# A change to a kernel

A Trainium2 kernel in raw Bass. Each change is traced through the code before it is run; then its result is given, and at the end why.

## The inputs

The reference program's inputs, by name, type and shape:

~~~text
x: float32 [6250, 128]
src: int32 [206250]
dst: int32 [206250]
edge_attr_16: float32 [206250, 16]
edge_attr_16_n2: float32 [206250, 16]
L0_gnn_weight: float32 [128, 128]
L0_gnn_bias: float32 [128]
L1_gnn_Wq: float32 [128, 64]
L1_gnn_Wang_k: float32 [128, 16]
L1_gnn_Wlin_k: float32 [128, 64]
L1_gnn_W1k: float32 [16, 64]
L1_gnn_b1k: float32 [64]
L1_gnn_W2k: float32 [64, 64]
L1_gnn_Wang_v: float32 [128, 16]
L1_gnn_Wlin_v: float32 [128, 128]
L1_gnn_W1v: float32 [16, 64]
L1_gnn_b1v: float32 [64]
L1_gnn_W2v: float32 [64, 128]
L1_gnn_Wdot: float32 [8, 8]
L1_gnn_Wout: float32 [128, 128]
~~~

## The kernel

This version passes the check below. Parts that the changes do not touch are left out, as marked.

~~~python
from contextlib import ExitStack
import numpy as np
import concourse.bass as bass
from concourse import mybir
F32 = mybir.dt.float32
BF16 = mybir.dt.bfloat16
F16 = mybir.dt.float16
I32 = mybir.dt.int32
F8 = mybir.dt.float8e4
FR = mybir.dt.float32r
U8 = mybir.dt.uint8
ALU = mybir.AluOpType
ACT = mybir.ActivationFunctionType
AX = mybir.AxisListType
P = 128
D = 128
DQ = 64
H = 8
EA = 16
HID = 64
GT = 4
GE = GT * P
HOPS = 5
ALPHA = 0.1
EPS = 1e-5
BIG = 2.0 ** 100
ROW = D + 2 * H
# ... lines 28 to 30 left out
WT = 8
# ... lines 32 to 35 left out
    held = eng.value_load(flag[0:1, 0:1], min_val=0, max_val=1)
# ... lines 37 to 39 left out
    held = {}
    def sem(name):
        if name not in held:
            held[name] = ctx.enter_context(nc.semaphore(name))
        return held[name]
# ... lines 45 to 63 left out
def program(nc, a, out):
    N = a["n_nodes"]
    NB = a["x"].shape[0] // P
    NP = NB * P
    TILES = a["src_cols"].shape[1]
    G = TILES // GT
# ... lines 70 to 73 left out
    parts = {kind: nc.dram_tensor(f"parts_{kind}", [2 * EA, G * GE], F32, kind="Internal").ap()
             for kind in ("sh", "ea")}
    x1_table = nc.dram_tensor("x1_table", [NP, D], F32, kind="Internal").ap()
    q_first = nc.dram_tensor("q_first", [G * GE + -(-NP // GE) * GE, DQ], F32, kind="Internal").ap()
    q_table = nc.dram_tensor("q_table", [NP, DQ], F32, kind="Internal").ap()
# ... lines 79 to 83 left out
    sums_table = nc.dram_tensor("sums_table", [G * GE, ROW], F32, kind="Internal").ap()
    next_table = nc.dram_tensor("next_table", [a["tile_dst"].shape[1], ROW], F32, kind="Internal").ap()
# ... lines 86 to 89 left out
    with ExitStack() as whole:
        def keep(name, shape, dt=F32):
            return whole.enter_context(nc.sbuf_tensor(name, shape, dt))
        ident = keep("ident", [P, P])
# ... lines 94 to 96 left out
        has_edges = keep("has_edges", [P, NB])
        x_res = keep("x_res", [P, NB, D])
        q_place = keep("q_place", [P, NB], I32)
        row_first = keep("row_first", [P, NB], I32)
        row_next = keep("row_next", [P, NB], I32)
# ... lines 102 to 105 left out
        spent = []
        find_crowded(nc, a, crowded, spent)
        sem = semaphores(nc, whole)
        build_by_lists(nc, sem, a, T_bytes, crowded, 0, same_row, ident, dinv, first_edge, last_edge, has_edges, NB, NP, G)
        build_adjacency(nc, sem, a, T_full, F32, parts, crowded, 1, q_first, same_row, ident, dinv, first_edge,
                        last_edge, has_edges, NB, NP, G, TRASH)
        locate_edges(nc, a, spent, ident, dinv, first_edge, last_edge, has_edges, by_place, dinv_s, src_s, fpos, q_place,
                     row_first, row_next, neg_table, keep_table, NB, G)
        with nc.sbuf_tensor("feats_hops", [P, NB, D], F32) as feats:
            propagate(nc, sem, a, T_bytes, crowded, 0, parts, q_first, ident, dinv_s, x_res, feats, by_block, NB, halves, G)
            propagate_full(nc, sem, a, as_matrix(T_full), crowded, 1, in_order["feats"], ident, dinv, x_res, feats, by_block, NB, halves)
# ... lines 117 to 126 stand in the diff
        def sb(name, shape, dt=F32):
            return ctx.enter_context(nc.sbuf_tensor("c_" + name, shape, dt))
        dst = sb("dst", [P, TILES], I32)
        later = sb("later", [P, TILES], I32)
# ... lines 131 to 137 left out
        spent.extend(held.num for held in (loaded, compared, joined))
        block = ctx.enter_context(nc.Block())
        @block.sync
        def _(sp):
            sp.dma_start(dst[:], a["dst"].rearrange("o (p t) -> (o p) t", p=P)).then_inc(loaded, 16)
            sp.dma_start(later[:], a["dst_later"].rearrange("o (p t) -> (o p) t", p=P)).then_inc(loaded, 16)
        @block.tensor
        def _(pe):
            pe.wait_ge(compared, 3)
            nc.tensor.matmul(over[:, 0:1], ones[:], most[:], start=True, stop=True).then_inc(joined, 1)
        @block.vector
        def _(dve):
            nc.vector.memset(ones[:], 1.0).then_inc(compared, 1)
            dve.wait_ge(loaded, 32)
            nc.vector.tensor_tensor(same[:], dst[:], later[:], ALU.is_equal).then_inc(compared, 1)
            dve.wait_ge(compared, 2)
            nc.vector.tensor_reduce(most[:], same[:], AX.X, ALU.max).then_inc(compared, 1)
            dve.wait_ge(joined, 1)
            nc.vector.tensor_scalar(crowded[:], over[:, 0:1], 0.5, None, ALU.is_gt).then_inc(compared, 1)
            dve.wait_ge(compared, 4)
def build_by_lists(nc, sem, a, T, flag, value, same_row, ident, dinv, first_edge, last_edge, has_edges, NB, NP, G):
    LO = NP // HI
# ... lines 160 to 162 left out
    BATCH = 32
    NBATCH = P // BATCH
    TILE = 8
    STAGE = 64
# ... lines 167 to 174 left out
    with ExitStack() as ctx:
        def sb(name, shape, kind=F32):
            return ctx.enter_context(nc.sbuf_tensor("lists_" + name, shape, kind))
# ... lines 178 to 199 left out
        rows = [sb(f"rows{s}", [P, 2, GE], I32) for s in range(2)]
# ... lines 201 to 214 left out
        staged = [sb(f"staged{s}", [P, STAGE // 2, LO], U8) for s in range(3)]
        deg = sb("deg", [P, NB])
        root = sb("root", [P, NB])
# ... lines 218 to 221 left out
        rows_ps = [ctx.enter_context(nc.psum_tensor(f"lists_rows_ps{r}", [P, 2, 512], F32)) for r in range(3)]
        turn_ps = [ctx.enter_context(nc.psum_tensor(f"lists_turn_ps{s}", [P, 512], F32)) for s in range(2)]
# ... lines 224 to 245 left out
        stored = [sem(f"stored{s}") for s in range(3)]
        fin = sem("fin")
        rooted = sem("rooted")
        block = ctx.enter_context(nc.Block())
# ... lines 250 to 360 left out
                def chain(ins):
                    done[0] += 1
                    ins.then_inc(dve_prep, 1)
                    dve.wait_ge(dve_prep, done[0])
# ... lines 365 to 476 left out
                def turn(m):
                    s = m % 2
                    pe.wait_ge(coded, m + 1)
                    if m >= 2:
                        pe.wait_ge(decoded, m - 1)
                    nc.tensor.transpose(turn_ps[s][:, 0:P], code[s][:].rearrange("p two e -> p (two e)"),
                                        ident[:]).then_inc(turned, 1)
# ... lines 484 to 521 left out
        def sb(name, shape, kind=F32):
            return ctx.enter_context(nc.sbuf_tensor(tag + name, shape, kind))
# ... lines 524 to 543 left out
        pause = sb("pause", [1, 1])
# ... lines 545 to 550 left out
        total = sb("total", [P, WT])
        whole = sb("whole", [P, WT], I32)
        part = sb("part", [P, WT])
# ... lines 554 to 565 left out
        before = sb("before", [P, NB])
        root = sb("root", [P, NB])
# ... lines 568 to 604 left out
        rooted = sem("rooted")
# ... lines 606 to 609 left out
        block = ctx.enter_context(nc.Block())
# ... lines 611 to 740 left out
                def chain(ins):
                    n_small[0] += 1
                    ins.then_inc(dve_prep, 1)
                    dve.wait_ge(dve_prep, n_small[0])
# ... lines 745 to 884 left out
    quads = [(b, min(4, NB - b)) for b in range(0, NB, 4)]
    NQ = len(quads)
# ... lines 887 to 893 left out
        def sb(name, shape, dt=F32):
            return ctx.enter_context(nc.sbuf_tensor(name, shape, dt))
# ... lines 896 to 907 left out
        x_in = sem("x_in")
# ... lines 909 to 923 left out
        scaled = sem("staged")
        summed = sem("summed")
        rounded = sem("part1")
        u_ready = sem("u_ready")
        block = ctx.enter_context(nc.Block())
# ... lines 929 to 1079 left out
        def _(pool):
            def body():
                nc.gpsimd.memset(zeros_q[:], 0.0).then_inc(zeros_set, 1)
            where(nc, pool, flag, value, body)
# ... lines 1084 to 1182 left out
    quads = [(b, min(4, NB - b)) for b in range(0, NB, 4)]
    NQ = len(quads)
    with ExitStack() as ctx:
        def sb(name, shape, dt=F32):
            return ctx.enter_context(nc.sbuf_tensor("full_" + name, shape, dt))
# ... lines 1188 to 1195 left out
        x_in = sem("x_in")
# ... lines 1197 to 1204 left out
        looped = sem("staged")
# ... lines 1206 to 1208 left out
        kept = sem("put_in_order")
        block = ctx.enter_context(nc.Block())
# ... lines 1211 to 1336 left out
def first_layer(nc, a, whole_sem, spent, NB, ident, x_res, feats, dinv, x1_table, q_out, q_place, q_table, G):
    Q = [(b, min(4, NB - b)) for b in range(0, NB, 4)]
    NQ = len(Q)
    with ExitStack() as ctx:
        def sb(name, shape, dt=F32):
            return ctx.enter_context(nc.sbuf_tensor(f"l0_{name}", shape, dt))
        def pair(name, shape):
            return [sb(f"{name}{s}", shape) for s in range(2)]
        def ps(name):
            return ctx.enter_context(nc.psum_tensor(f"l0_{name}", [P, 512], F32))
        def sem(name):
            held = ctx.enter_context(nc.semaphore(f"l0_{name}"))
            spent.append(held.num)
            return held
        w = sb("w", [D, D])
        eps = sb("eps", [P, 1])
        share = sb("share", [P, NB])
        bias_row = sb("bias_row", [P, D])
        f_t = pair("f_t", [D, 4, P])
        z = pair("z", [P, 4, D])
        stats = pair("stats", [P, 4, 6])
        mv = pair("mv", [P, 4, 2])
        sd = pair("sd", [P, 4])
        rs = pair("rs", [P, 4])
        x_t = pair("x_t", [D, 4, P])
        wq_t = sb("wq_t", [DQ, D])
        wdot = sb("wdot", [DQ, DQ])
        wqd = sb("wqd", [D, DQ])
        q_all = sb("q_all", [P, NB, DQ])
        middle = G // 2 * GE
        mid_dst = sb("mid_dst", [P, 1], I32)
# ... lines 1368 to 1370 left out
        mid_q = sb("mid_q", [P, DQ])
        f_ps = [ps("f_ps0"), ps("f_ps1")]
        y_ps = [ps("y_ps0"), ps("y_ps1")]
        x_ps = [ps("x_ps0"), ps("x_ps1")]
        q_ps = [ps("q_ps0"), ps("q_ps1")]
        w_in, wdot_clear, const, q_ready = sem("w_in"), sem("wdot_clear"), sem("const"), sem("q_ready")
        mid_in, mid_set, mid_stored = sem("mid_in"), sem("mid_set"), sem("mid_stored")
        mid_got = whole_sem("mid_got")
        shared, biased = sem("shared"), sem("biased")
        f_turned, f_copied, multiplied, summed = sem("f_turned"), sem("f_copied"), sem("multiplied"), sem("summed")
        measured, aggregated, rooted, inverted = sem("measured"), sem("aggregated"), sem("rooted"), sem("inverted")
        normalised, stored = sem("normalised"), sem("stored")
        x_turned, x_copied, q_done, q_kept, q_tabled = (sem("x_turned"), sem("x_copied"), sem("q_done"), sem("q_kept"),
                                                        sem("q_tabled"))
        q_scattered = whole_sem("q_scattered")
        block = ctx.enter_context(nc.Block())
# ... lines 1387 to 1429 left out
            def turn(q):
                if q >= 2:
                    pe.wait_ge(f_copied, q - 1)
                for j in range(Q[q][1]):
                    tr = nc.tensor.transpose(f_ps[q % 2][:, j * P:(j + 1) * P], feats[:, Q[q][0] + j, :], ident[:])
                tr.then_inc(f_turned, 1)
            def multiply(q):
                pe.wait_ge(f_copied, q + 1)
                if q >= 2:
                    pe.wait_ge(summed, q - 1)
                for j in range(Q[q][1]):
                    mm = nc.tensor.matmul(y_ps[q % 2][:, j * D:(j + 1) * D], f_t[q % 2][:, j, :], w[:], start=True, stop=True)
                mm.then_inc(multiplied, 1)
            def turn_x(q):
                pe.wait_ge(normalised, q + 1)
                if q >= 2:
                    pe.wait_ge(x_copied, q - 1)
                for j in range(Q[q][1]):
                    tr = nc.tensor.transpose(x_ps[q % 2][:, j * P:(j + 1) * P], x_res[:, Q[q][0] + j, :], ident[:])
                tr.then_inc(x_turned, 1)
# ... lines 1450 to 1473 left out
            def copy_f(q):
                act.wait_ge(f_turned, q + 1)
                if q >= 2:
                    act.wait_ge(multiplied, q - 1)
                nc.scalar.copy(f_t[q % 2][:, 0:Q[q][1], :], cols(f_ps[q % 2], q)).then_inc(f_copied, 1)
            def root(q):
                n = Q[q][1]
                act.wait_ge(aggregated, q + 1)
                nc.scalar.activation(sd[q % 2][:, 0:n], mv[q % 2][:, 0:n, 1], ACT.Sqrt, bias=eps[:, 0:1]).then_inc(rooted, 1)
            def copy_x(q):
                act.wait_ge(x_turned, q + 1)
                if q >= 2:
                    act.wait_ge(q_done, q)
                nc.scalar.copy(x_t[q % 2][:, 0:Q[q][1], :], cols(x_ps[q % 2], q)).then_inc(x_copied, 1)
            def keep_q(q):
                n = Q[q][1]
                act.wait_ge(q_done, q + 2)
                nc.scalar.copy(quad(q_all, q), q_ps[q % 2][:, 0:n * DQ].rearrange("p (j c) -> p j c", c=DQ)).then_inc(q_kept, 1)
# ... lines 1492 to 1505 left out
        def _(dve):
# ... lines 1507 to 1512 left out
            def measure(q):
# ... lines 1514 to 1518 left out
                for j in range(n):
                    last = nc.vector.scalar_tensor_tensor(
# ... lines 1521 to 1524 left out
                for j in range(n):
                    last = nc.vector.bn_stats(stats[s][:, j, :], z[s][:, j, :])
                last.then_inc(measured, 1)
                dve.wait_ge(measured, q + 1)
                for j in range(n):
                    last = nc.vector.bn_aggr(mv[s][:, j, :], stats[s][:, j, :])
                last.then_inc(aggregated, 1)
            def normalise(q):
# ... lines 1533 to 1537 left out
                for j in range(n):
                    last = nc.vector.tensor_scalar(x_res[:, b + j, :], z[s][:, j, :], mv[s][:, j, 0:1], rs[s][:, j:j + 1],
                                                   ALU.subtract, ALU.mult)
                last.then_inc(normalised, 1)
            for q in range(NQ + 1):
                if q < NQ:
                    measure(q)
                if q >= 1:
                    normalise(q - 1)
                if q == 1:
                    dve.wait_ge(mid_in, 16)
                    nc.vector.tensor_scalar(mid_low[:], mid_dst[:], P - 1, None, ALU.bitwise_and).then_inc(mid_set, 1)
                    nc.vector.tensor_scalar(mid_high[:], mid_dst[:], 7, None, ALU.logical_shift_right).then_inc(mid_set, 1)
                    dve.wait_ge(mid_set, 2)
# ... lines 1552 to 1800 stand in the diff
    C = a["chain_dst"].shape[1]
    B = a["tile_dst"].shape[1] // P
    with ExitStack() as ctx:
        def sb(name, shape, dt=F32):
            return ctx.enter_context(nc.sbuf_tensor(f"s_{name}", shape, dt))
# ... lines 1806 to 1822 left out
        turned = [ctx.enter_context(nc.psum_tensor(f"s_turned{c}", [P, 512], F32)) for c in range(4)]
# ... lines 1824 to 1833 left out
        steps = ctx.enter_context(nc.semaphore("s_steps"))
        small = ctx.enter_context(nc.semaphore("s_small"))
        kept = ctx.enter_context(nc.semaphore("s_kept"))
        stored = ctx.enter_context(nc.semaphore("s_stored"))
# ... lines 1838 to 1840 left out
        spent.extend(held.num for held in (tiles_in, chain_in, counted, steps, small, kept, stored, scanned, turn_done, copied, src_in,
                                              place_set, ordered_done, src_set, *out_done, *back_in))
        block = ctx.enter_context(nc.Block())
        quads = [(b, min(4, B - b)) for b in range(0, B, 4)]
# ... lines 1845 to 1863 left out
        def _(pool):
            nc.gpsimd.iota(iota_i[:], [[1, P]], base=0, channel_multiplier=0).then_inc(counted, 1)
# ... lines 1866 to 1877 left out
        def _(act):
            for n, into in enumerate((dinv_s, q_place)):
                act.wait_ge(ordered_done, n + 1)
                nc.scalar.copy(into[:], order_ps[n][:, 0:NB]).then_inc(copied, 1)
            for n, (b0, size) in enumerate(quads):
                act.wait_ge(turn_done, n + 1)
                nc.scalar.copy(fpos[:, b0 * P:(b0 + size) * P], turned[n][:, 0:size * P]).then_inc(copied, 1)
            act.wait_ge(copied, len(quads) + 2)
# ... lines 1886 to 1888 left out
            def chain(ins):
                done[0] += 1
                ins.then_inc(small, 1)
                dve.wait_ge(small, done[0])
# ... lines 1893 to 1943 left out
def edge_attention(nc, a, whole_sem, spent, parts, x1_table, src_ix, q_first, same_row, neg_table, keep_table, sums_table, ident,
                   fpos, G):
    N = G // 2
    BATCH = 4
    before = list(spent)
    spent.clear()
    NBATCH = -(-N // BATCH)
    LAG = 7
# ... lines 1952 to 1954 left out
    with ExitStack() as ctx:
        def sb(name, shape, dt=F32):
            return ctx.enter_context(nc.sbuf_tensor(f"e_{name}", shape, dt))
        def pair(name, shape, dt=F32):
            return [sb(f"{name}{s}", shape, dt) for s in range(2)]
        def sem(name):
            held = ctx.enter_context(nc.semaphore(f"e_{name}"))
            spent.append(held.num)
            return held
# ... lines 1964 to 1975 left out
        by_head = sb("by_head", [P, 2 * H])
# ... lines 1977 to 1984 left out
        x_t = pair("x_t", [P, 2, GE])
# ... lines 1986 to 1997 left out
        weight = sb("weight", [P, 2 * P])
# ... lines 1999 to 2009 left out
        w_in = sem("w_in")
# ... lines 2011 to 2013 left out
        const = sem("const")
# ... lines 2015 to 2021 left out
        stored = sems("stored")
# ... lines 2023 to 2030 left out
        block = ctx.enter_context(nc.Block())
        n_w = 16 * 12
        def group(i, g):
            return g * N + i
        def on(i):
            return 0 <= i < N
# ... lines 2037 to 2345 left out
        def _(dve):
# ... lines 2347 to 2432 left out
            for i in ITERATIONS:
# ... lines 2434 to 2441 left out
                if on(j):
                    finish_values(i, j)
                if chain_at(i) is not None:
                    find_most(chain_at(i))
                if chain_at(i - 1) is not None:
# ... lines 2447 to 2455 stand in the diff
    B = next_table.shape[0] // P
    W = B * P
    PART = HALF * GT
    with ExitStack() as ctx:
        def sb(name, shape, dt=F32):
# ... lines 2461 to 2466 stand in the diff
        start = sb("start", [P, TILES], I32)
        later = sb("later", [P, TILES], I32)
        link = sb("link", [P, TILES + 1])
        apart = sb("apart", [H, TILES + 1])
# ... lines 2471 to 2474 left out
        dens = sb("dens", [H, TILES])
        run_dens = sb("run_dens", [H, W])
        ones = sb("ones", [H, D])
# ... lines 2478 to 2500 stand in the diff
            return t[0:rows_, at:at + PART].rearrange("c (p t) -> c t p", t=GT)
        def by_part(ps, rows_):
            return ps[0:rows_, 0:PART].rearrange("c (t p) -> c t p", t=GT)
        @block.sync
        def _(sp):
            clear_spent(sp, spent)
            sp.dma_start(heads[0:HALF, :, :, :].rearrange("p h k r -> p h (k r)"),
                         sums_table.rearrange("(h p r) c -> p h (r c)", h=2, p=HALF)[:, :, 0:K * ROW]
# ... lines 2509 to 2518 stand in the diff
            nc.gpsimd.memset(sums[:, TILES:W], 0.0).then_inc(const, 1)
            nc.gpsimd.memset(run_dens[:, TILES:W], 0.0).then_inc(const, 1)
            nc.gpsimd.memset(most[:, TILES:W], -BIG).then_inc(const, 1)
            pool.wait_ge(const, 4)
            per = D // H
            nc.gpsimd.affine_select(out=spread[:], in_=ones[:], compare_op=ALU.is_ge, fill=0.0, base=0,
                                    pattern=[[1, D]], channel_multiplier=-per).then_inc(const, 1)
# ... lines 2526 to 2540 stand in the diff
            def turn(ps, n, c0, c1, done):
                g, half = sets[n]
                for t in range(GT):
                    tr = nc.tensor.transpose(ps[0:c1 - c0, t * HALF:(t + 1) * HALF],
                                             heads[0:HALF, half, g * GT + t, c0:c1], ident[0:HALF, 0:HALF])
                tr.then_inc(done, 1)
# ... lines 2547 to 2561 left out
            for c, src in enumerate((most, run_dens)):
                for b in range(B):
                    tr = nc.tensor.transpose(head_ps[c][:, b * H:(b + 1) * H], src[:, b * P:(b + 1) * P],
                                             ident[0:H, 0:H])
                tr.then_inc(back_heads, 1)
            pe.wait_ge(scaled, 4)
            for n, (b0, size) in enumerate(quads):
                for j in range(size):
# ... lines 2570 to 2575 stand in the diff
                act.wait_ge(dens_turned, n + 1)
                nc.scalar.copy(in_order(dens, H, n), by_part(head_ps[n], H)).then_inc(dens_kept, 1)
            for n in range(4):
                act.wait_ge(sums_turned, n + 1)
                nc.scalar.copy(in_order(sums, P, n), by_part(sum_ps[n], P)).then_inc(sums_kept, 1)
            act.wait_ge(steps, 3)
            nc.scalar.activation(top[:], drop[:], ACT.Exp).then_inc(fell, 1)
            for c in range(2):
                act.wait_ge(back_heads, c + 1)
                nc.scalar.copy(next_rows[:, :, D + c * H:D + (c + 1) * H],
                               head_ps[c][:, 0:B * H].rearrange("p (b h) -> p b h", h=H)).then_inc(rows_kept, 1)
            for n, (b0, size) in enumerate(quads):
# ... lines 2588 to 2596 stand in the diff
            nc.vector.tensor_tensor(link[:, 1:TILES + 1], start[:], later[:], ALU.is_equal).then_inc(flags, 1)
            nc.vector.memset(link[:, 0:1], 0.0).then_inc(flags, 1)
            dve.wait_ge(flags, 2)
# ... lines 2600 to 2619 left out
            for n in range(4):
                dve.wait_ge(spread_done, n + 1)
                at = slice(n * PART, (n + 1) * PART)
                nc.vector.tensor_tensor(sums[:, at], sum_ps[n][:, 0:PART], sums[:, at], ALU.mult).then_inc(steps, 1)
# ... lines 2624 to 2655 stand in the diff
    from concourse.bass_utils import run_bass_kernel_spmd as _run
    n_nodes, n_edges = inputs["x"].shape[0], inputs["src"].shape[0]
    np_rows = (n_nodes // P + 1) * P
    padded = -(-n_edges // (2 * WE)) * 2 * WE
    def rows(v, n):
        return np.concatenate([v, np.zeros((n - v.shape[0],) + v.shape[1:], v.dtype)])
    fill = np.full(padded - n_edges, n_nodes, np.int32)
    src = np.concatenate([np.asarray(inputs["src"], np.int32), fill])
    dst = np.concatenate([np.asarray(inputs["dst"], np.int32), fill])
# ... lines 2665 to 2712 left out
~~~

## The check

Each version is built for the chip and then run in the instruction-level simulator with its race detector on. The run must end, and the outputs must be finite and agree with the reference within bounds. A version can fail by a data race, a semaphore race, a deadlock, NaN or inf, wrong values, a read of memory that it has not written, or a refusal by the build. The simulator fills memory that was never written with NaN and refuses most reads of bytes that still belong to an earlier tile. The race detector takes semaphore waits and drains, with what follows from them, as order. Queue order serves between TensorE's matmuls and transposes, except in the row-tile case below; on another engine it does not order a compute instruction's write after an earlier compute instruction's read, whatever the distance. It also counts as data races, when nothing orders them, two engines on one PSUM bank and 32-partition quadrant, reads included; two matmuls from different row tiles of one tiling mode into one bank and quadrant; and two Pool instructions in which different Q7 cores both read or both write the same 16 partitions, the cores being counted from each operand's start partition. A wait on an engine's compute instruction covers its earlier compute instructions. Most reads of SBUF or PSUM bytes last written under another tensor's name are refused, padding included.

## Change 1, to the kernel above

~~~diff
--- before.py
+++ after.py
@@ -117,10 +117,7 @@
             first_layer(nc, a, sem, spent, NB, ident, x_res, feats, dinv_s, x1_table, q_first, q_place, q_table, G)
         edge_attention(nc, a, sem, spent, parts, x1_table, src_s, q_first, same_row, neg_table, keep_table, sums_table, ident,
                        fpos, G)
-        with nc.sbuf_tensor("feats_edges", [P, NB, D], F32) as feats:
-            attention_output(nc, a, sem, spent, sums_table, next_table, x1_table, ident, row_first, row_next, has_edges, x_res, feats,
-                             NB, G)
-            node_layer(nc, sem, spent, "l1", NB, N, ident, x_res, feats, a["Wout"], None, out, None, None, None, None, G)
+        last_layer(nc, a, sem, spent, sums_table, next_table, x1_table, ident, row_first, row_next, has_edges, x_res, out, NB, N, G)
 def find_crowded(nc, a, crowded, spent):
     TILES = a["dst"].shape[1] // P
     with ExitStack() as ctx:
@@ -1552,249 +1549,6 @@
                     nc.vector.scalar_tensor_tensor(out=mid_ix[:], in0=mid_low[:], scalar=float(NB), in1=mid_high[:],
                                                    op0=ALU.mult, op1=ALU.add).then_inc(mid_set, 1)
             dve.wait_ge(normalised, NQ)
-def node_layer(nc, whole_sem, spent, tag, NB, N, ident, x_res, feats, weight, bias, out, a, q_out, q_place, q_table, G):
-    with ExitStack() as ctx:
-        def sb(name, shape, dt=F32):
-            return ctx.enter_context(nc.sbuf_tensor(f"{tag}_{name}", shape, dt))
-        def pair(name, shape):
-            return [sb(f"{name}{s}", shape) for s in range(2)]
-        def ps(name):
-            return ctx.enter_context(nc.psum_tensor(f"{tag}_{name}", [P, 512], F32))
-        def sem(name):
-            held = ctx.enter_context(nc.semaphore(f"{tag}_{name}"))
-            spent.append(held.num)
-            return held
-        with_q = q_out is not None
-        w = sb("w", [D, D])
-        eps = sb("eps", [P, 1])
-        stage = pair("stage", [P, D])
-        f_t = pair("f_t", [D, P])
-        z = pair("z", [P, D])
-        stats = pair("stats", [P, 6])
-        mv = pair("mv", [P, 2])
-        sd = pair("sd", [P, 1])
-        rs = pair("rs", [P, 1])
-        normed = pair("normed", [P, D])
-        pause = sb("pause", [1, 1])
-        tps = [ps("tps0"), ps("tps1")]
-        yps = [ps("yps0"), ps("yps1")]
-        if bias is not None:
-            bias_row = sb("bias_row", [P, D])
-        if with_q:
-            x_t = pair("x_t", [D, P])
-            wq_t = sb("wq_t", [DQ, D])
-            wdot = sb("wdot", [DQ, DQ])
-            wqd = sb("wqd", [D, DQ])
-            q_all = sb("q_all", [P, NB, DQ])
-            middle = G // 2 * GE
-            mid_dst = sb("mid_dst", [P, 1], I32)
-            mid_q = sb("mid_q", [P, DQ])
-            tqs = [ps("tqs0"), ps("tqs1")]
-            qps = [ps("qps0"), ps("qps1")]
-        w_in = sem("w_in")
-        const = sem("const")
-        if bias is not None:
-            biased = sem("biased")
-        staged = sem("staged")
-        f_turned = sem("f_turned")
-        f_copied = sem("f_copied")
-        multiplied = sem("multiplied")
-        summed = sem("summed")
-        steps = sem("steps")
-        aggregated = sem("aggregated")
-        rooted = sem("rooted")
-        inverted = sem("inverted")
-        normalised = sem("normalised")
-        kept = sem("kept")
-        stored = sem("stored")
-        if with_q:
-            x_turned = sem("x_turned")
-            x_copied = sem("x_copied")
-            q_done = sem("q_done")
-            q_kept = sem("q_kept")
-            q_stored = whole_sem("q_scattered")
-            q_tabled = sem("q_tabled")
-            mid_in = sem("mid_in")
-            mid_got = whole_sem("mid_got")
-            mid_stored = sem("mid_stored")
-        block = ctx.enter_context(nc.Block())
-        LAG = 3
-        def over_blocks(eng, step):
-            peeled = LAG + 3
-            pairs = max(0, (NB - peeled) // 2)
-            for i in range(min(peeled, NB + LAG)):
-                step(i, i % 2)
-            if pairs:
-                with eng.Fori(peeled // 2, peeled // 2 + pairs) as k:
-                    step(k * 2, 0)
-                    step(k * 2 + 1, 1)
-            for i in range(peeled + 2 * pairs, NB + LAG):
-                step(i, i % 2)
-        def on(i, lag):
-            return not isinstance(i, int) or 0 <= i - lag < NB
-        def later(b):
-            return not isinstance(b, int) or b >= 2
-        n_w = 16 * (1 + (bias is not None) + (1 + H) * with_q)
-        @block.sync
-        def _(sp):
-            sp.dma_start(w[:], weight).then_inc(w_in, 16)
-            if bias is not None:
-                sp.dma_start(bias_row[:], bias.to_broadcast([P, D])).then_inc(w_in, 16)
-            if with_q:
-                sp.dma_start(wq_t[:], a["wq_t"]).then_inc(w_in, 16)
-                sp.wait_ge(const, 2)
-                for h in range(H):
-                    e = DQ // H
-                    sp.dma_start(wdot[h * e:(h + 1) * e, h * e:(h + 1) * e], a["Wdot"]).then_inc(w_in, 16)
-                sp.dma_start(mid_dst[:], a["dst"][:, middle:middle + 1].to_broadcast([P, 1])).then_inc(mid_in, 16)
-                sp.wait_ge(q_kept, NB)
-                sp.dma_start(q_table.rearrange("(b p) q -> p b q", p=P), q_all[:]).then_inc(q_tabled, 16)
-            sp.wait_ge(kept, NB)
-            whole, rest = divmod(N, P)
-            if with_q:
-                sp.dma_start(out, x_res[:]).then_inc(stored, 16)
-                sp.wait_ge(mid_got, 16)
-                sp.wait_ge(q_stored, 16 * NB)
-                sp.dma_start(q_out[middle:middle + 1, :], mid_q[0:1, :]).then_inc(mid_stored, 16)
-                sp.wait_ge(stored, 16)
-                sp.wait_ge(mid_stored, 16)
-            else:
-                sp.dma_start(out[0:whole * P, :].rearrange("(b p) d -> p b d", p=P),
-                             x_res[:, 0:whole, :]).then_inc(stored, 16)
-                if rest:
-                    sp.dma_start(out[whole * P:N, :], x_res[0:rest, whole, :]).then_inc(stored, 16)
-                sp.wait_ge(stored, 16 + 16 * (rest > 0))
-        @block.gpsimd
-        def _(pool):
-            nc.gpsimd.memset(eps[:], EPS).then_inc(const, 1)
-            if with_q:
-                nc.gpsimd.memset(wdot[:], 0.0).then_inc(const, 1)
-            def step(b, s):
-                if not on(b, 0):
-                    return
-                if later(b):
-                    pool.wait_ge(f_turned, b - 1)
-                nc.gpsimd.tensor_copy(stage[s][:], feats[:, bass.ds(b, 1), :].rearrange("p o d -> p (o d)")
-                                      ).then_inc(staged, 1)
-            over_blocks(pool, step)
-            if with_q:
-                pool.wait_ge(q_kept, NB)
-                for b in range(NB):
-                    nc.gpsimd.indirect_dma_start(
-                        q_out, bass.IndirectOffsetOnAxis(ap=q_place[:, b:b + 1], axis=0),
-                        q_all[:, b, :], None).then_inc(q_stored, 16)
-                pool.wait_ge(mid_in, 16)
-                pool.wait_ge(q_tabled, 16)
-                nc.gpsimd.indirect_dma_start(
-                    mid_q[:], None, q_table,
-                    bass.IndirectOffsetOnAxis(ap=mid_dst[:, 0:1], axis=0)).then_inc(mid_got, 16)
-                pool.wait_ge(q_stored, 16 * NB)
-        @block.tensor
-        def _(pe):
-            pe.wait_ge(w_in, n_w)
-            if with_q:
-                nc.tensor.matmul(qps[1][:, 0:DQ], wq_t[:], wdot[:], start=True, stop=True).then_inc(q_done, 1)
-            extra = 1 if with_q else 0
-            def turn(b, s):
-                pe.wait_ge(staged, b + 1)
-                if later(b):
-                    pe.wait_ge(f_copied, b - 1)
-                nc.tensor.transpose(tps[s][:, 0:P], stage[s][:], ident[:]).then_inc(f_turned, 1)
-            def multiply(b, s):
-                pe.wait_ge(f_copied, b + 1)
-                if later(b):
-                    pe.wait_ge(summed, b - 1)
-                nc.tensor.matmul(yps[s][:, 0:D], f_t[s][:], w[:], start=True, stop=True).then_inc(multiplied, 1)
-            def turn_x(b, s):
-                pe.wait_ge(normalised, b + 1)
-                if later(b):
-                    pe.wait_ge(x_copied, b - 1)
-                nc.tensor.transpose(tqs[s][:, 0:P], normed[s][:], ident[:]).then_inc(x_turned, 1)
-            def queries(b, s):
-                pe.wait_ge(x_copied, b + 1)
-                pe.wait_ge(q_kept, b - 1) if later(b) else pe.wait_ge(const, 3)
-                nc.tensor.matmul(qps[s][:, 0:DQ], x_t[s][:], wqd[:], start=True, stop=True).then_inc(q_done, 1)
-            def step(i, s):
-                if on(i, 0):
-                    turn(i, s)
-                if on(i, 1):
-                    multiply(i - 1, 1 - s)
-                if with_q and on(i, 2):
-                    turn_x(i - 2, s)
-                if with_q and on(i, 3):
-                    queries(i - 3, 1 - s)
-            over_blocks(pe, step)
-        @block.scalar
-        def _(act):
-            act.wait_ge(const, 1)
-            if with_q:
-                act.wait_ge(q_done, 1)
-                nc.scalar.copy(wqd[:], qps[1][:, 0:DQ]).then_inc(const, 1)
-            def copy_f(b, s):
-                act.wait_ge(f_turned, b + 1)
-                if later(b):
-                    act.wait_ge(multiplied, b - 1)
-                nc.scalar.copy(f_t[s][:], tps[s][:, 0:P]).then_inc(f_copied, 1)
-            def root(b, s):
-                act.wait_ge(aggregated, b + 1)
-                nc.scalar.activation(sd[s][:], mv[s][:, 1:2], ACT.Sqrt, bias=eps[:, 0:1]).then_inc(rooted, 1)
-            def copy_x(b, s):
-                act.wait_ge(x_turned, b + 1)
-                if later(b):
-                    act.wait_ge(q_done, b)
-                nc.scalar.copy(x_t[s][:], tqs[s][:, 0:P]).then_inc(x_copied, 1)
-            def keep_q(b, s):
-                act.wait_ge(q_done, b + 2)
-                nc.scalar.copy(q_all[:, bass.ds(b, 1), :].rearrange("p o d -> p (o d)"),
-                               qps[s][:, 0:DQ]).then_inc(q_kept, 1)
-            def step(i, s):
-                if on(i, 0):
-                    copy_f(i, s)
-                if on(i, 1):
-                    root(i - 1, 1 - s)
-                if with_q and on(i, 2):
-                    copy_x(i - 2, s)
-                if with_q and on(i, 3):
-                    keep_q(i - 3, 1 - s)
-            over_blocks(act, step)
-        @block.vector
-        def _(dve):
-            if bias is not None:
-                dve.wait_ge(w_in, 32)
-                dve.wait_ge(w_in, n_w)
-                nc.vector.tensor_tensor(x_res[:], x_res[:],
-                                        bias_row[:].unsqueeze(1).to_broadcast([P, NB, D]),
-                                        ALU.add).then_inc(biased, 1)
-                dve.wait_ge(biased, 1)
-            def of_block(b):
-                return x_res[:, bass.ds(b, 1), :].rearrange("p o d -> p (o d)")
-            def measure(b, s):
-                dve.wait_ge(multiplied, b + 1)
-                if later(b):
-                    dve.wait_ge(kept, b - 1)
-                nc.vector.tensor_tensor(z[s][:], yps[s][:, 0:D], of_block(b), ALU.add).then_inc(summed, 1)
-                dve.wait_ge(summed, b + 1)
-                nc.vector.bn_stats(stats[s][:], z[s][:]).then_inc(steps, 1)
-                dve.wait_ge(steps, b + 1)
-                nc.vector.memset(pause[:], 0.0)
-                nc.vector.bn_aggr(mv[s][:], stats[s][:]).then_inc(aggregated, 1)
-            def normalise(b, s):
-                dve.wait_ge(rooted, b + 1)
-                nc.vector.reciprocal(rs[s][:], sd[s][:]).then_inc(inverted, 1)
-                dve.wait_ge(inverted, b + 1)
-                if with_q and later(b):
-                    dve.wait_ge(x_turned, b - 1)
-                nc.vector.tensor_scalar(normed[s][:], z[s][:], mv[s][:, 0:1], rs[s][:, 0:1],
-                                        ALU.subtract, ALU.mult).then_inc(normalised, 1)
-                nc.vector.tensor_scalar(of_block(b), z[s][:], mv[s][:, 0:1], rs[s][:, 0:1],
-                                        ALU.subtract, ALU.mult).then_inc(kept, 1)
-            def step(i, s):
-                if on(i, 1):
-                    measure(i - 1, 1 - s)
-                if on(i, 2):
-                    normalise(i - 2, s)
-            over_blocks(dve, step)
-            dve.wait_ge(kept, NB)
 def locate_edges(nc, a, spent, ident, dinv, first_edge, last_edge, has_edges, by_place, dinv_s, src_s, fpos, q_place, row_first,
                  row_next, neg_table, keep_table, NB, G):
     N = G // 2
@@ -2447,9 +2201,13 @@
                     add_weights(chain_at(i - 1))
                 if on(i):
                     keys(i)
-def attention_output(nc, a, whole_sem, spent, sums_table, next_table, x1_table, ident, row_first, row_next, has_edges, x_res, feats,
-                     NB, G):
+def last_layer(nc, a, whole_sem, spent, sums_table, next_table, x1_table, ident, row_first, row_next, has_edges, x_res, out,
+               NB, nodes, G):
     N = G // 2
+    Q = [(b, min(4, NB - b)) for b in range(0, NB, 4)]
+    NQ = len(Q)
+    PARTS = [(b, min(8, NB - b)) for b in range(0, NB, 8)]
+    NPARTS = len(PARTS)
     TILES = G * GT
     K = 2 * GT
     HALF = N // 2
@@ -2461,6 +2219,8 @@
             return ctx.enter_context(nc.sbuf_tensor(f"o_{name}", shape, dt))
         def sem(name):
             return ctx.enter_context(nc.semaphore(f"o_{name}"))
+        def pair(name, shape):
+            return [sb(f"{name}{s}", shape) for s in range(2)]
         rows = sb("rows", [P, NB, ROW])
         more = sb("more", [P, NB, ROW])
         heads = sb("heads", [P, 2, K, ROW])
@@ -2478,23 +2238,35 @@
         spread = sb("spread", [H, D])
         next_rows = sb("next_rows", [P, B, ROW])
         peak = sb("peak", [P, NB, H])
-        fall = [sb(f"fall{n}", [P, NB, H]) for n in range(2)]
-        scale = fall
-        part = [peak, sb("part", [P, NB, H])]
-        total, inverse = part
+        fall = sb("fall", [P, 2, NB, H])
+        scale = [fall[:, n, :, :] for n in range(2)]
+        share = [sb(f"share{n}", [P, NB, H]) for n in range(2)]
+        w = sb("w", [D, D])
+        eps = sb("eps", [P, 1])
+        f_t = pair("f_t", [D, 4, P])
+        z = pair("z", [P, 4, D])
+        stats = pair("stats", [P, 4, 6])
+        mv = pair("mv", [P, 4, 2])
+        sd = pair("sd", [P, 4])
+        rs = pair("rs", [P, 4])
         sum_ps = [ctx.enter_context(nc.psum_tensor(f"o_sum_ps{n}", [P, 512], F32)) for n in range(4)]
         head_ps = [ctx.enter_context(nc.psum_tensor(f"o_head_ps{n}", [P, 512], F32)) for n in range(4)]
-        first_got, next_got = whole_sem("first_got"), whole_sem("next_got")
+        first_got, next_got = whole_sem("first_got"), [whole_sem(f"next_got{p}") for p in range(NPARTS)]
         heads_in, start_in, table_out = sem("heads_in"), sem("start_in"), sem("table_out")
         const, flags = sem("const"), sem("flags")
         most_turned, dens_turned, sums_turned = sem("most_turned"), sem("dens_turned"), sem("sums_turned")
         tops_kept, dens_kept, sums_kept = sem("tops_kept"), sem("dens_kept"), sem("sums_kept")
         steps, fell, spread_done, scaled, scanned = sem("steps"), sem("fell"), sem("spread_done"), sem("scaled"), sem("scanned")
         back, back_heads, rows_kept = sem("back"), sem("back_heads"), sem("rows_kept")
-        merged, exped, x_in = sem("merged"), sem("exped"), sem("x_in")
+        fallen, chained, exped, x_in = sem("fallen"), sem("chained"), sem("exped"), sem("x_in")
+        w_in, merged, normalised, stored = sem("w_in"), sem("merged"), sem("normalised"), sem("stored")
+        f_turned, f_copied, multiplied, summed = sem("f_turned"), sem("f_copied"), sem("multiplied"), sem("summed")
+        measured, aggregated, rooted, inverted = sem("measured"), sem("aggregated"), sem("rooted"), sem("inverted")
+        f_ps, y_ps = sum_ps[0:2], sum_ps[2:4]
         block = ctx.enter_context(nc.Block())
         sets = [(g, half) for g in range(2) for half in range(2)]
         quads = [(b, min(4, B - b)) for b in range(0, B, 4)]
+        of_part = [[q for q, (b, n) in enumerate(Q) if p0 <= b < p0 + size] for p0, size in PARTS]
         def in_order(t, rows_, n):
             g, half = sets[n]
             at = (g * N + half * HALF) * GT
@@ -2509,10 +2281,20 @@
                          ).then_inc(heads_in, 16)
             sp.dma_start(start[:], a["tile_start"].to_broadcast([P, TILES])).then_inc(start_in, 16)
             sp.dma_start(later[:], a["tile_later"].to_broadcast([P, TILES])).then_inc(start_in, 16)
+            sp.dma_start(w[:], a["Wout"]).then_inc(w_in, 16)
             sp.dma_start(x_res[:], x1_table.rearrange("(p b) d -> p b d", b=NB)).then_inc(x_in, 16)
             sp.wait_ge(rows_kept, len(quads) + 2)
             sp.dma_start(next_table.rearrange("(b p) r -> p b r", p=P), next_rows[:]).then_inc(table_out, 16)
-            sp.wait_ge(x_in, 16)
+            for q, (b, n) in enumerate(Q):
+                sp.wait_ge(normalised, q + 1)
+                whole = min(n, nodes // P - b)
+                if whole > 0:
+                    sp.dma_start(out[b * P:(b + whole) * P, :].rearrange("(j p) d -> p j d", p=P),
+                                 x_res[:, b:b + whole, :]).then_inc(stored, 16)
+                if whole < n and nodes > (b + whole) * P:
+                    sp.dma_start(out[(b + whole) * P:nodes, :],
+                                 x_res[0:nodes - (b + whole) * P, b + whole, :]).then_inc(stored, 16)
+            sp.wait_ge(stored, 16 * sum((b < nodes // P) + (b <= nodes // P < b + n and nodes % P > 0) for b, n in Q))
         @block.gpsimd
         def _(pool):
             nc.gpsimd.memset(ones[:], 1.0).then_inc(const, 1)
@@ -2526,15 +2308,18 @@
             pool.wait_ge(const, 5)
             nc.gpsimd.affine_select(out=spread[:], in_=spread[:], compare_op=ALU.is_ge, fill=0.0, base=per - 1,
                                     pattern=[[-1, D]], channel_multiplier=per).then_inc(const, 1)
+            nc.gpsimd.memset(eps[:], EPS).then_inc(const, 1)
+            pool.wait_ge(heads_in, 16)
             for b in range(NB):
                 nc.gpsimd.indirect_dma_start(
                     rows[:, b, :], None, sums_table,
                     bass.IndirectOffsetOnAxis(ap=row_first[:, b:b + 1], axis=0)).then_inc(first_got, 16)
             pool.wait_ge(table_out, 16)
-            for b in range(NB):
-                nc.gpsimd.indirect_dma_start(
-                    more[:, b, :], None, next_table,
-                    bass.IndirectOffsetOnAxis(ap=row_next[:, b:b + 1], axis=0)).then_inc(next_got, 16)
+            for p, (b0, size) in enumerate(PARTS):
+                for b in range(b0, b0 + size):
+                    nc.gpsimd.indirect_dma_start(
+                        more[:, b, :], None, next_table,
+                        bass.IndirectOffsetOnAxis(ap=row_next[:, b:b + 1], axis=0)).then_inc(next_got[p], 16)
         @block.tensor
         def _(pe):
             pe.wait_ge(heads_in, 16)
@@ -2570,6 +2355,24 @@
                     tr = nc.tensor.transpose(sum_ps[n][:, j * P:(j + 1) * P], sums[:, (b0 + j) * P:(b0 + j + 1) * P],
                                              ident[:])
                 tr.then_inc(back, 1)
+            pe.wait_ge(w_in, 16)
+            pe.wait_ge(rows_kept, len(quads) + 2)
+            for p in range(NPARTS):
+                pe.wait_ge(merged, p + 1)
+                for q in of_part[p]:
+                    if q >= 2:
+                        pe.wait_ge(f_copied, q - 1)
+                    for j in range(Q[q][1]):
+                        tr = nc.tensor.transpose(f_ps[q % 2][:, j * P:(j + 1) * P], rows[:, Q[q][0] + j, 0:D], ident[:])
+                    tr.then_inc(f_turned, 1)
+                for q in of_part[p]:
+                    pe.wait_ge(f_copied, q + 1)
+                    if q >= 2:
+                        pe.wait_ge(summed, q - 1)
+                    for j in range(Q[q][1]):
+                        mm = nc.tensor.matmul(y_ps[q % 2][:, j * D:(j + 1) * D], f_t[q % 2][:, j, :], w[:],
+                                              start=True, stop=True)
+                    mm.then_inc(multiplied, 1)
         @block.scalar
         def _(act):
             for n in range(4):
@@ -2588,9 +2391,26 @@
                 act.wait_ge(back, n + 1)
                 nc.scalar.copy(next_rows[:, b0:b0 + size, 0:D],
                                sum_ps[n][:, 0:size * P].rearrange("p (b d) -> p b d", d=D)).then_inc(rows_kept, 1)
-            for n in range(2):
-                act.wait_ge(merged, 2 + n)
-                nc.scalar.activation(scale[n][:], fall[n][:], ACT.Exp).then_inc(exped, 1)
+            act.wait_ge(const, 7)
+            for p in range(NPARTS + 1):
+                if p < NPARTS:
+                    b0, size = PARTS[p]
+                    act.wait_ge(fallen, p + 1)
+                    nc.scalar.activation(fall[:, :, b0:b0 + size, :], fall[:, :, b0:b0 + size, :], ACT.Exp).then_inc(exped, 1)
+                if p >= 1:
+                    for q in of_part[p - 1]:
+                        n = Q[q][1]
+                        act.wait_ge(aggregated, q + 1)
+                        nc.scalar.activation(sd[q % 2][:, 0:n], mv[q % 2][:, 0:n, 1], ACT.Sqrt,
+                                             bias=eps[:, 0:1]).then_inc(rooted, 1)
+                if p < NPARTS:
+                    for q in of_part[p]:
+                        n = Q[q][1]
+                        act.wait_ge(f_turned, q + 1)
+                        if q >= 2:
+                            act.wait_ge(multiplied, q - 1)
+                        nc.scalar.copy(f_t[q % 2][:, 0:n, :],
+                                       f_ps[q % 2][:, 0:n * P].rearrange("p (j c) -> p j c", c=P)).then_inc(f_copied, 1)
         @block.vector
         def _(dve):
             dve.wait_ge(start_in, 32)
@@ -2624,32 +2444,77 @@
             dve.wait_ge(steps, 7)
             nc.vector.tensor_tensor_scan(out=sums[:, TILES - 1::-1], data0=link[:, TILES:0:-1], data1=sums[:, TILES - 1::-1],
                                          initial=0.0, op0=ALU.mult, op1=ALU.add).then_inc(scaled, 4)
-            def of_head(v):
-                return v[:].unsqueeze(3).to_broadcast([P, NB, H, D // H])
-            def by_head(v):
-                return v[:, :, 0:D].rearrange("p b (h c) -> p b h c", h=H)
             done = [0]
             def chain(ins):
                 done[0] += 1
-                ins.then_inc(merged, 1)
-                dve.wait_ge(merged, done[0])
+                ins.then_inc(chained, 1)
+                dve.wait_ge(chained, done[0])
+            def find_falls(p):
+                b0, size = PARTS[p]
+                at = slice(b0, b0 + size)
+                dve.wait_ge(next_got[p], 16 * size)
+                chain(nc.vector.tensor_tensor(peak[:, at, :], rows[:, at, D:D + H], more[:, at, D:D + H], ALU.max))
+                nc.vector.tensor_tensor(fall[:, 0, at, :], rows[:, at, D:D + H], peak[:, at, :], ALU.subtract)
+                nc.vector.tensor_tensor(fall[:, 1, at, :], more[:, at, D:D + H], peak[:, at, :], ALU.subtract).then_inc(fallen, 1)
+            def merge(p):
+                b0, size = PARTS[p]
+                at = slice(b0, b0 + size)
+                dve.wait_ge(exped, p + 1)
+                nc.vector.tensor_tensor(share[0][:, at, :], rows[:, at, D + H:ROW], scale[0][:, at, :], ALU.mult)
+                chain(nc.vector.tensor_tensor(share[1][:, at, :], more[:, at, D + H:ROW], scale[1][:, at, :], ALU.mult))
+                chain(nc.vector.tensor_tensor(share[0][:, at, :], share[0][:, at, :], share[1][:, at, :], ALU.add))
+                chain(nc.vector.reciprocal(share[1][:, at, :], share[0][:, at, :]))
+                chain(nc.vector.tensor_tensor(share[1][:, at, :], share[1][:, at, :],
+                                              has_edges[:, at].unsqueeze(2).to_broadcast([P, size, H]), ALU.mult))
+                nc.vector.tensor_tensor(scale[0][:, at, :], scale[0][:, at, :], share[1][:, at, :], ALU.mult)
+                chain(nc.vector.tensor_tensor(scale[1][:, at, :], scale[1][:, at, :], share[1][:, at, :], ALU.mult))
+                for n, src in enumerate((rows, more)):
+                    last = nc.vector.tensor_tensor(
+                        src[:, at, 0:D].rearrange("p b (h c) -> p b h c", h=H),
+                        src[:, at, 0:D].rearrange("p b (h c) -> p b h c", h=H),
+                        scale[n][:, at, :].unsqueeze(3).to_broadcast([P, size, H, D // H]), ALU.mult)
+                chain(last)
+                nc.vector.tensor_tensor(rows[:, at, 0:D], rows[:, at, 0:D], more[:, at, 0:D], ALU.add).then_inc(merged, 1)
+            def measure(q):
+                b, n = Q[q]
+                s = q % 2
+                dve.wait_ge(multiplied, q + 1)
+                if q >= 2:
+                    dve.wait_ge(normalised, q - 1)
+                nc.vector.tensor_tensor(z[s][:, 0:n, :], y_ps[s][:, 0:n * D].rearrange("p (j d) -> p j d", d=D),
+                                        x_res[:, b:b + n, :], ALU.add).then_inc(summed, 1)
+                dve.wait_ge(summed, q + 1)
+                for j in range(n):
+                    last = nc.vector.bn_stats(stats[s][:, j, :], z[s][:, j, :])
+                last.then_inc(measured, 1)
+                dve.wait_ge(measured, q + 1)
+                for j in range(n):
+                    last = nc.vector.bn_aggr(mv[s][:, j, :], stats[s][:, j, :])
+                last.then_inc(aggregated, 1)
+            def normalise(q):
+                b, n = Q[q]
+                s = q % 2
+                dve.wait_ge(rooted, q + 1)
+                nc.vector.reciprocal(rs[s][:, 0:n], sd[s][:, 0:n]).then_inc(inverted, 1)
+                dve.wait_ge(inverted, q + 1)
+                for j in range(n):
+                    last = nc.vector.tensor_scalar(x_res[:, b + j, :], z[s][:, j, :], mv[s][:, j, 0:1], rs[s][:, j:j + 1],
+                                                   ALU.subtract, ALU.mult)
+                last.then_inc(normalised, 1)
             dve.wait_ge(first_got, 16 * NB)
-            dve.wait_ge(next_got, 16 * NB)
-            chain(nc.vector.tensor_tensor(peak[:], rows[:, :, D:D + H], more[:, :, D:D + H], ALU.max))
-            chain(nc.vector.tensor_tensor(fall[0][:], rows[:, :, D:D + H], peak[:], ALU.subtract))
-            chain(nc.vector.tensor_tensor(fall[1][:], more[:, :, D:D + H], peak[:], ALU.subtract))
-            for n, src in enumerate((rows, more)):
-                dve.wait_ge(exped, n + 1)
-                chain(nc.vector.tensor_tensor(part[n][:], src[:, :, D + H:ROW], scale[n][:], ALU.mult))
-            chain(nc.vector.tensor_tensor(total[:], part[0][:], part[1][:], ALU.add))
-            chain(nc.vector.reciprocal(inverse[:], total[:]))
-            chain(nc.vector.tensor_tensor(inverse[:], inverse[:], has_edges[:].unsqueeze(2).to_broadcast([P, NB, H]),
-                                          ALU.mult))
-            for n, src in enumerate((rows, more)):
-                chain(nc.vector.tensor_tensor(scale[n][:], scale[n][:], inverse[:], ALU.mult))
-                chain(nc.vector.tensor_tensor(by_head(src), by_head(src), of_head(scale[n]), ALU.mult))
-            chain(nc.vector.tensor_tensor(feats[:], rows[:, :, 0:D], more[:, :, 0:D], ALU.add))
-_OUT = ((6250, 128), "float32")
+            dve.wait_ge(x_in, 16)
+            for p in range(NPARTS + 1):
+                if p < NPARTS:
+                    find_falls(p)
+                if p >= 1:
+                    for q in of_part[p - 1]:
+                        measure(q)
+                if p < NPARTS:
+                    merge(p)
+                if p >= 1:
+                    for q in of_part[p - 1]:
+                        normalise(q)
+            dve.wait_ge(normalised, NQ)
 def kernel(**inputs):
     import concourse.bacc as _bacc
     from concourse import mybir as _mybir
~~~

### Trace

1. The hunks, in order.
- Program: the `feats_edges` scope, `attention_output` and `node_layer` become one `last_layer`.
- `node_layer` is removed with its semaphores, PSUM and stage buffers.
- The header adds `Q`, `PARTS`, `NPARTS` and `pair`.
- Buffers: `fall` becomes one [P, 2, NB, H] tensor, with `share`, `w`, `eps`, `f_t`, `z`, `stats`, `mv`, `sd`, `rs` added. `f_ps, y_ps = sum_ps[0:2], sum_ps[2:4]` reuses banks. `next_got` becomes a list.
- Sync loads `w` and stores the output by quads.
- Pool adds `eps`, a `heads_in` wait and gathers by part.
- PE adds transposes and matmuls, ACT adds Exp, Sqrt and copies, DVE adds the part pipeline.
- `_OUT` is deleted.

2. Sizes. With 6250 nodes, NB = 48 + 1 = 49. `Q` has 13 entries: twelve of 4 blocks and (48, 1). `PARTS` has 7 entries: six of 8 and (48, 1). `of_part` is [0,1], [2,3], ..., [10,11], [12], so every quad lies in exactly one part.

3. Does SBUF grow? `feats` frees 49·128·4 = 25088 bytes per partition. `w` adds 512, `f_t` and `z` 4096 each, the extra share tensor 1568, and the statistics a few hundred. The sum falls, so space closes.

4. PSUM stays at 4 + 4 tensors of one bank. Can the new transposes hit a bank still in use? DVE reads `sum_ps[n]` in the spread products; PE later does `pe.wait_ge(scaled, 4)`, and that increment comes from a scan after `dve.wait_ge(steps, 7)`. ACT's last reads of `sum_ps` are the `next_rows` copies. PE waits `rows_kept, len(quads) + 2`, the full count: 2 head copies plus one per quad. Both reader groups are finished before `f_ps` or `y_ps` is written.

5. PE and ACT on `f_ps` and `f_t`. For q = 0 and 1 the slots are new. For q = 2, PE waits `f_copied` 1, so quad 0 has left bank 0. ACT's copy of quad 2 waits `multiplied` 1, so `f_t[0]` has been consumed. For q = 12, PE waits `f_copied` 11 (quad 10 copied) and ACT waits `multiplied` 11. The slot is the same one each time.

6. `y_ps`: multiply(2) waits `summed` 1, which is measure(0), the earlier user of that bank; multiply(12) waits `summed` 11, which is measure(10). The four matmuls of a quad start in disjoint columns and none accumulates. The Trainium skill's PSUM page says `first_mm` clears bits and not data, so the earlier columns survive. Operands are fp32 with K = M = N = 128, and the output is `rows_block @ w`, in the right orientation.

7. Is there a wait cycle? DVE trip 0: find_falls(0), then merge(0) after `exped` 1. ACT trip 0: Exp after `fallen` 1, then copies 0 and 1, which need `f_turned` after `merged` 1. PE part 0 turns 0 and 1 and multiplies both. DVE trip 1: find_falls(1), measure(0) and (1), merge(1) with `exped` 2, normalise(0) and (1). ACT trip 1: Exp(1) needs only `fallen` 2, then the roots need `aggregated`, then copies 2 and 3 need `merged` 2. PE multiply(2) needs `summed` 1, already posted. Trip 6 measures 10 and 11 before merge(6), so multiply(12) can run. Trip 7: measure(12), root(12), normalise(12). Every wait points backwards.

8. Slot reuse in the statistics. measure(2) waits `normalised` 1, which covers the readers of `z[0]`, `mv[0]` and `rs[0]` by normalise(0). measure(3) waits 2. Is `stats[0]` free? normalise(0) waited `rooted` 1, which follows ACT's wait on `aggregated` 1. Is `sd[0]` free for root(2)? `aggregated` 3 comes after DVE waited `inverted` 1. The writes of bn_stats, bn_aggr and reciprocal are each waited before their reader; an increment on the last of a loop covers the earlier ones.

9. The merge. `share[0]` has no increment of its own, but the following `chain` on `share[1]` covers it. The sum, reciprocal and mask are each chained. The first `scale` product is covered by the second's chain, and the `rows` product by `chain(last)`. The final addition increments `merged`, which now only PE reads; DVE uses `chained`. The values equal the old formula, since `scale` is the exponentiated `fall`.

10. Exp in place: its input and output are the same view `fall[:, :, b0:b0 + size, :]`, after `fallen` on the second subtraction, which covers the first. DVE waits `exped` before reading. Later parts touch other columns, and ranges of 8 and then 1 blocks leave none unwritten. Broadcast operands have three free dimensions, as before.

11. Gathers. `next_got[p]` receives 16·size, namely 128 or 16, and is waited at that full count before `more` is read. `first_got` is 784. Within one part all increments are needed, so no partial count is mistaken. Pool's extra `heads_in` wait depends only on a sync DMA issued at the start. `const` reaches 7 with `eps`, and ACT waits 7 before Sqrt.

12. `x_res`: the sync reload from `x1_table` is waited by DVE with `x_in` 16 before any measure. measure(q) reads its blocks and `summed` is waited before normalise(q) writes them. Each store waits `normalised` q + 1, and later writes go to other blocks.

13. Output. q = 0 stores rows 0 to 511; q = 11 starts at b = 44 and `whole` = 4. q = 12 has `whole` = 0, then stores rows 6144 to 6249 from 106 partitions. The final wait is 16·(12 + 1) = 208, matching 13 DMAs. `w` is waited by PE with `w_in` 16.

14. Semaphores. Are numbers cleared by `clear_spent(sp, spent)` handed out in the same block? The old final phases took 22 + 2 + 14 = 38; this one takes 35 local and 8 whole, 43 in all. The allocator's order and the other counts are left out, so this remains a small open risk.

15. `_OUT` is deleted and no hunk restores it. Is it read? The printed part of `kernel` takes `n_nodes` from the inputs and never names it; lines 2665 to 2712 are left out. A use there would stop the build with an undefined name. No printed line shows such a use, so it stays a risk rather than a finding.

16. Weighing. The printed lines give no unordered pair, cycle or wrong count. The riskiest new access is the reuse of `sum_ps` as `f_ps` and `y_ps`, closed by `pe.wait_ge(rows_kept, len(quads) + 2)` together with `pe.wait_ge(scaled, 4)`. The unseen `_OUT` use and the larger semaphore demand keep some doubt. The forecast is a pass.

Verdict before the run: it passes the check (chance of passing: 77 in 100).

### Result

The version passed the check. It also gave the right result on a Trainium2 chip.

## Why change 1 passed

A near version deadlocked:

~~~text
DeadlockException: Deadlock detected!
simulate(): machine quiescent with 18 timeline(s) still parked — deadlock:
  core 0 I-60232: parked on SemWait { wait: SyncWait { sync_type: semaphore, id: 190, ant_name: Some("o_normalised"), wait_mode: sem_ge_imm, wait_value: Some(1), wait_reg: None }, receive_overhead_ns: 0 }
  core 0 I-60690: parked on SemWait { wait: SyncWait { sync_type: semaphore, id: 191, ant_name: Some("o_merged"), wait_mode: sem_ge_imm, wait_value: Some(2), wait_reg: None }, receive_overhead_ns: 12 }
[cut]
~~~

From that version to this one:

~~~diff
--- before.py
+++ after.py
@@ -2268,5 +2268,4 @@
         quads = [(b, min(4, B - b)) for b in range(0, B, 4)]
         of_part = [[q for q, (b, n) in enumerate(Q) if p0 <= b < p0 + size] for p0, size in PARTS]
-        part_of = [p for p in range(NPARTS) for q in of_part[p]]
         def in_order(t, rows_, n):
             g, half = sets[n]
@@ -2359,19 +2358,18 @@
             pe.wait_ge(w_in, 16)
             pe.wait_ge(rows_kept, len(quads) + 2)
-            for q in range(NQ + 1):
-                if q < NQ:
-                    b0, n = Q[q]
-                    pe.wait_ge(merged, part_of[q] + 1)
+            for p in range(NPARTS):
+                pe.wait_ge(merged, p + 1)
+                for q in of_part[p]:
                     if q >= 2:
                         pe.wait_ge(f_copied, q - 1)
-                    for j in range(n):
-                        tr = nc.tensor.transpose(f_ps[q % 2][:, j * P:(j + 1) * P], rows[:, b0 + j, 0:D], ident[:])
+                    for j in range(Q[q][1]):
+                        tr = nc.tensor.transpose(f_ps[q % 2][:, j * P:(j + 1) * P], rows[:, Q[q][0] + j, 0:D], ident[:])
                     tr.then_inc(f_turned, 1)
-                if q >= 1:
-                    pe.wait_ge(f_copied, q)
-                    if q >= 3:
-                        pe.wait_ge(summed, q - 2)
-                    for j in range(Q[q - 1][1]):
-                        mm = nc.tensor.matmul(y_ps[(q - 1) % 2][:, j * D:(j + 1) * D], f_t[(q - 1) % 2][:, j, :], w[:],
+                for q in of_part[p]:
+                    pe.wait_ge(f_copied, q + 1)
+                    if q >= 2:
+                        pe.wait_ge(summed, q - 1)
+                    for j in range(Q[q][1]):
+                        mm = nc.tensor.matmul(y_ps[q % 2][:, j * D:(j + 1) * D], f_t[q % 2][:, j, :], w[:],
                                               start=True, stop=True)
                     mm.then_inc(multiplied, 1)
~~~

The place most easily broken is the ring between PE and DVE. In trip 1, DVE runs find_falls(1), measure(0), measure(1) and only then merge(1). measure(1) executes `dve.wait_ge(multiplied, q + 1)`, value 2, so quad 1 must be multiplied before the second `merged` increment. The second loop `for q in of_part[p]:` in PE guarantees this: with p = 0 it multiplies quads 0 and 1, and only p = 1 waits for `merged` 2.

The near version turned quad q before it multiplied quad q - 1. At q = 2 it executed `pe.wait_ge(merged, part_of[q] + 1)`, value 2, with only quad 0 multiplied. multiply(1) stood behind that wait, and merge(1) stood on DVE behind measure(1). The message shows I-60690 parked on `o_merged` at 2, which is PE's wait. It also shows I-60232 on `o_normalised` at 1: sync's first store wait, since normalise(0) comes after merge(1). DVE's park on `multiplied` is likely among the cut lines. The rule comes from the code: each engine takes its waits in order, and these formed a cycle. The near version on a chip: not run.

The trace in hindsight. The forecast was right. Step 7 decided it: "PE part 0 turns 0 and 1 and multiplies both" comes before `merged` 2 is needed, exactly what the near version lacked. Step 16 ranked the `sum_ps` reuse as riskiest; its closing waits are real.

Step 10 is false in "Broadcast operands have three free dimensions": the `has_edges` operand, `[P, size, H]`, has two; only the `scale` operand has three. This does not alter the verdict.

The counts 13 stores, 208, 784, `const` 7 and 43 semaphores against 38 recount correctly. Steps 14 and 15 rested on left-out lines; the pass settles both doubts, semaphore supply and `_OUT`, for this build.

To carry over. When phases of two engines are fused into one software pipeline with batches of different size, walk the first batch boundary: check that every result the other engine awaits before its next batch is issued before this engine waits for that batch.
